# A change to a kernel

A Trainium2 kernel in raw Bass. Each change is traced through the code before it is run; then its result is given, and at the end why.

## The inputs

From the reference program:

~~~python
kernel_name = 'mk_adj_resnorm_d2_adj_r2_ad8cc3'
~~~

The reference program's inputs, by name, type and shape:

~~~text
x: float32 [32, 256, 256]
adj: bool [32, 256, 256]
L0_gnn_gamma: float32 [256]
L0_gnn_beta: float32 [256]
L0_gnn_w_qkv: float32 [1536, 256]
L0_gnn_w_out: float32 [256, 512]
L0_gnn_b_out: float32 [256]
L1_gnn_Wq: float32 [256, 256]
L1_gnn_Wk: float32 [256, 256]
L1_gnn_Wv: float32 [256, 256]
L1_gnn_Wo: float32 [256, 256]
L1_gnn_bo: float32 [256]
~~~

## The kernel

This version passes the check below.

~~~python
from contextlib import ExitStack
import concourse.bass as bass
from concourse import mybir
F32 = mybir.dt.float32
F16 = mybir.dt.float16
U8 = mybir.dt.uint8
ALU = mybir.AluOpType
ACT = mybir.ActivationFunctionType
P = 128
GRAPHS, NODES, EMB = 32, 256, 256
HD = 64
NT = NODES // P
ET = EMB // P
VW = HD + 1
SCALE = HD ** -0.5
BIG = 3.0e38
WSCALE = 64.0
EPS = 1e-5
DMA = 16
INPUT_T, QK, V, ATTN_T, OUT = "input_t", "qk", "v", "attn_t", "out"
ALL = 2 * GRAPHS
FIRST_J, LAST_J = -3, ALL + 1
PEEL = 4
class Layer:
    def __init__(self, index, heads, heads_before, plan):
        self.index, self.heads, self.pairs, self.inner, self.plan = index, heads, heads // 2, heads * HD, plan
        self.first = index * GRAPHS
        self.head_base = heads_before - self.first * heads
LAYER0 = Layer(0, 8, 0,
               [(0, QK, 0, 1), (1, QK, 1, 1), (2, QK, 2, 1), (3, QK, 3, 1), (3, ATTN_T, 0, -1),
                (4, V, 0, 1), (4, ATTN_T, 1, -1), (5, INPUT_T, 0, 2), (6, OUT, 0, -1), (7, V, 1, 1)])
LAYER1 = Layer(1, 4, 8 * GRAPHS,
               [(0, QK, 0, 2), (1, V, 0, 1), (1, INPUT_T, 0, 3), (2, ATTN_T, 0, -1), (2, QK, 1, 2),
                (3, OUT, 0, -1)])
LAYERS = (LAYER0, LAYER1)
TRANSITION = {GRAPHS - 1: [(0, QK, 0, 1), (1, QK, 1, 1), (2, INPUT_T, 0, 2), (3, ATTN_T, 0, -1),
                           (3, ATTN_T, 1, -1), (4, V, 0, 1), (5, OUT, 0, -1), (6, QK, 0, 2), (7, QK, 1, 2),
                           (7, INPUT_T, 0, 3)],
              GRAPHS: [(0, QK, 0, 2), (1, V, 0, 1), (1, INPUT_T, 0, 3), (2, ATTN_T, 0, -1), (2, ATTN_T, 1, -1),
                       (2, QK, 1, 2), (3, OUT, 0, -1)]}
class Iteration:
    def __init__(self, i, u, layer=None):
        self.i, self.u, self.j = i, u, 2 * i + u
        self.fixed = isinstance(self.j, int)
        self.layer = layer or LAYERS[self.j >= GRAPHS]
    def plan(self):
        return TRANSITION.get(self.j, self.layer.plan) if self.fixed else self.layer.plan
    def before(self):
        return iteration_of(self.j - 1) if self.fixed else Iteration(self.i, self.u - 1, self.layer)
def iteration_of(j):
    return Iteration(j // 2, j % 2)
class Graph:
    def __init__(self, it, t):
        self.it, self.t = it, t
        t += it.u
        self.n, self.turn, self.par = 2 * it.i + t, it.i + t // 2, t % 2
        self.live = not it.fixed or 0 <= self.n < ALL
        self.layer = LAYERS[self.n >= GRAPHS] if it.fixed else it.layer
        self.index = self.n - self.layer.first
    def head(self, h):
        return self.n * self.layer.heads + self.layer.head_base + h
    def pair(self, p):
        return self.n * self.layer.pairs + self.layer.head_base // 2 + p
    def after(self, t):
        return Graph(self.it, self.t + t)
    def is_number(self, n):
        return self.it.fixed and self.n == n
def chunk_order():
    order = [(kind, index, it.j + shift) for it in map(iteration_of, range(FIRST_J, LAST_J + 1))
             for _, kind, index, shift in it.plan() if 0 <= it.j + shift < ALL]
    split = [key for key in order if key[0] != OUT]
    return {key: n for n, key in enumerate(order)}, {key: n for n, key in enumerate(split)}
PLACE, SPLIT_PLACE = chunk_order()
def place(kind, index, graph, places=PLACE):
    if graph.it.fixed:
        return places.get((kind, index, graph.n), -1)
    ly, steady = graph.layer, graph.layer.first + 8
    each = places[kind, index, steady + 1] - places[kind, index, steady]
    return each * (graph.n - steady) + places[kind, index, steady]
def through(kind, index, graph):
    return place(kind, index, graph) + 1
class Chunk:
    def __init__(self, it, step, kind, index, shift):
        self.step, self.kind, self.index, self.graph = step, kind, index, Graph(it, shift)
        self.count = place(kind, index, self.graph)
        self.split = place(kind, index, self.graph, SPLIT_PLACE) if kind != OUT else None
        known = self.graph.n if it.fixed else it.layer.first + 8
        self.bank = PLACE.get((kind, index, known), 0) % 2
def chunks(it, step):
    found = [Chunk(it, *entry) for entry in it.plan() if entry[0] == step]
    return [c for c in found if c.graph.live]
def chunks_before(it, step):
    return chunks(it, step - 1) if step else chunks(it.before(), it.before().layer.heads - 1)
def due(count):
    return not isinstance(count, int) or count > 0
def over_graphs(eng, iteration):
    for j in range(FIRST_J, PEEL):
        iteration(iteration_of(j))
    for layer in LAYERS:
        last = layer.first + GRAPHS
        with eng.Fori((layer.first + PEEL) // 2, (last - PEEL) // 2) as i:
            iteration(Iteration(i, 0, layer))
            iteration(Iteration(i, 1, layer))
        for j in range(last - PEEL, min(last + PEEL - 1, LAST_J) + 1):
            iteration(iteration_of(j))
def build(nc, x, adj, gamma, beta, wqkv0, wo0, bo0, wq1, wk1, wv1, wo1, bo1, out):
    with ExitStack() as ctx:
        def sb(name, shape, dtype=F32):
            return ctx.enter_context(nc.sbuf_tensor(name, shape, dtype))
        def psum(name):
            return ctx.enter_context(nc.psum_tensor(name, [P, 512], F32))
        def sem(name):
            return ctx.enter_context(nc.semaphore(name))
        score_ps = [psum(f"score_ps{b}") for b in range(2)]
        probT_ps = [psum(f"probT_ps{b}") for b in range(2)]
        value_ps = [psum(f"value_ps{b}") for b in range(2)]
        work_ps = [psum(f"work_ps{b}") for b in range(2)]
        ident = sb("ident", [P, P])
        eps_t = sb("eps_t", [P, NT])
        minus_half = sb("minus_half", [P, NT])
        minus_one = sb("minus_one", [P, NT])
        gamma_b = sb("gamma_b", [P, EMB])
        beta_b = sb("beta_b", [P, EMB])
        mid = sb("mid", [P, GRAPHS, NT, EMB])
        x_in = [sb(f"x_in{b}", [P, NT, EMB]) for b in range(2)]
        x_res = [sb(f"x_res{b}", [P, NT, EMB]) for b in range(2)]
        adj_in = [sb(f"adj_in{b}", [P, NT, NODES], U8) for b in range(2)]
        mask = [sb(f"mask{b}", [P, NT, NODES]) for b in range(2)]
        normed = sb("normed", [P, NT, EMB])
        scaled = sb("scaled", [P, NT, EMB])
        h_in = [sb(f"h_in{b}", [P, NT, EMB]) for b in range(2)]
        hT_hi = [sb(f"hT_hi{b}", [P, ET, NODES], F16) for b in range(2)]
        hT_lo = [sb(f"hT_lo{b}", [P, ET, NODES], F16) for b in range(2)]
        qk_hi = sb("qk_hi", [P, 4, 2 * NODES], F16)
        qk_lo = sb("qk_lo", [P, 4, 2 * NODES], F16)
        qk_stack = [sb(f"qk_stack{b}", [P, 2, 4, 2 * NODES], F16) for b in range(2)]
        k_swap = [sb(f"k_swap{b}", [P, 2, 4, NODES], F16) for b in range(2)]
        v_hi = [sb(f"v_hi{b}", [P, NT, 8, VW], F16) for b in range(2)]
        v_lo = [sb(f"v_lo{b}", [P, NT, 8, HD], F16) for b in range(2)]
        low_max = sb("low_max", [P, 2, NT])
        prob = [sb(f"prob{b}", [P, NT, NODES]) for b in range(2)]
        probT_hi = [sb(f"probT_hi{b}", [P, NT, NODES], F16) for b in range(2)]
        probT_lo = [sb(f"probT_lo{b}", [P, NT, NODES], F16) for b in range(2)]
        inv_sum = sb("inv_sum", [P, 2, NT, 2])
        attn = [sb(f"attn{b}", [P, NT, 8 * HD]) for b in range(2)]
        attnT_hi = sb("attnT_hi", [P, NT, 4, P], F16)
        attnT_lo = sb("attnT_lo", [P, NT, 4, P], F16)
        y = [sb(f"y{b}", [P, NT, EMB]) for b in range(2)]
        y_out = [sb(f"y_out{b}", [P, NT, EMB]) for b in range(2)]
        class Stats:
            def __init__(self, name):
                self.parts = sb(f"{name}_parts", [P, NT, 6])
                self.mv = sb(f"{name}_mv", [P, NT, 2])
                self.vpe = sb(f"{name}_vpe", [P, NT])
                self.rstd = sb(f"{name}_rstd", [P, NT])
                self.mr = sb(f"{name}_mr", [P, NT])
                self.nmr = sb(f"{name}_nmr", [P, NT])
        class Norm:
            def __init__(self, name, stats):
                self.stats = stats
                self.bn_done = sem(f"{name}_bn_done")
                self.mv_done = sem(f"{name}_mv_done")
                self.vpe_done = sem(f"{name}_vpe_done")
                self.rstd_done = sem(f"{name}_rstd_done")
                self.mr_done = sem(f"{name}_mr_done")
                self.nmr_done = sem(f"{name}_nmr_done")
        class Weights:
            def __init__(self, ly):
                self.w_hi = sb(f"w_hi{ly.index}", [P, ET, 3 * ly.inner], F16)
                self.w_lo = sb(f"w_lo{ly.index}", [P, ET, 3 * ly.inner], F16)
                self.wo_hi = sb(f"wo_hi{ly.index}", [P, ly.pairs, EMB], F16)
                self.wo_lo = sb(f"wo_lo{ly.index}", [P, ly.pairs, EMB], F16)
                self.bias = sb(f"bias{ly.index}", [P, EMB])
        x_loaded = [sem(f"x_loaded{b}") for b in range(2)]
        adj_loaded = [sem(f"adj_loaded{b}") for b in range(2)]
        res_loaded = [sem(f"res_loaded{b}") for b in range(2)]
        stored = [sem(f"stored{b}") for b in range(2)]
        stacked = [sem(f"stacked{half}") for half in range(2)]
        x_norm = Norm("x", Stats("x_stats"))
        y_norm = Norm("y", Stats("y_stats"))
        x_normed, x_scaled, h_ready = sem("x_normed"), sem("x_scaled"), sem("h_ready")
        res_ready = sem("res_ready")
        mask_raw = sem("mask_raw")
        mask_ready = sem("mask_ready")
        finished = sem("finished")
        work_done, work_hi_done, work_read = sem("work_done"), sem("work_hi_done"), sem("work_read")
        scores_done, masked, probs = sem("scores_done"), sem("masked"), sem("probs")
        probT_done, probT_hi_done, probT_lo_done = sem("probT_done"), sem("probT_hi_done"), sem("probT_lo_done")
        values_done = sem("values_done")
        inv_done, attn_done = sem("inv_done"), sem("attn_done")
        qk_weights_loaded, v_weights_loaded = sem("qk_weights_loaded"), sem("v_weights_loaded")
        out_weights_loaded, weights1_loaded = sem("out_weights_loaded"), sem("weights1_loaded")
        affine_loaded, biases_loaded = sem("affine_loaded"), sem("biases_loaded")
        weights_hi, weights_lo = sem("weights_hi"), sem("weights_lo")
        zeroed, constants = sem("zeroed"), sem("constants")
        sp_passed, pool_passed, dve_passed = sem("sp_passed"), sem("pool_passed"), sem("dve_passed")
        weights = [Weights(ly) for ly in LAYERS]
        w0, w1 = weights
        stage0 = mid[:, 20:26].rearrange("p g t e -> p (g t e)").rearrange("p (c n) -> p c n", c=ET)
        stage_o0 = mid[:, 26:28].rearrange("p g t e -> p (g t) e")
        stage1 = mid[:, 28:31].rearrange("p g t e -> p (g t e)").rearrange("p (c n) -> p c n", c=ET)
        stage_o1 = mid[:, 31:32].rearrange("p g t e -> p (g t) e")
        def of_role(array, ly, k):
            return array[:, :, 0:2 * ly.inner].rearrange("p c (r k n) -> p c r k n", k=2, n=P)[:, :, :, k, :]
        def of_pair(array, p):
            return array[:, :, 2 * P * p:2 * P * (p + 1)]
        def of_values(array, ly):
            return array[:, :, 2 * ly.inner:]
        pieces = [(qk_weights_loaded, 2 * ET * DMA, of_pair(stage0, p), of_pair(w0.w_hi, p), of_pair(w0.w_lo, p))
                  for p in range(LAYER0.pairs)]
        pieces += [(v_weights_loaded, DMA, of_values(stage0, LAYER0), of_values(w0.w_hi, LAYER0),
                    of_values(w0.w_lo, LAYER0)),
                   (out_weights_loaded, DMA, stage_o0, w0.wo_hi[:, :, :], w0.wo_lo[:, :, :]),
                   (weights1_loaded, (2 * ET + 2) * DMA, stage1, w1.w_hi[:, :, :], w1.w_lo[:, :, :]),
                   (weights1_loaded, (2 * ET + 2) * DMA, stage_o1, w1.wo_hi[:, :, :], w1.wo_lo[:, :, :])]
        V_PIECE, OUT_PIECE = LAYER0.pairs, LAYER0.pairs + 1
        split_after = {(-2, 4): pieces[:V_PIECE], (-2, 7): pieces[V_PIECE:OUT_PIECE + 1],
                       (-1, 7): pieces[OUT_PIECE + 1:]}
        def pieces_after(it, step):
            return split_after.get((it.j, step), []) if it.fixed else []
        def normed_inputs(it):
            shifts = {-2: [2, 3], -1: []}.get(it.j, [2]) if it.fixed else [2]
            found = [(Graph(it, t), n == 1) for n, t in enumerate(shifts)]
            return [(g, second) for g, second in found if g.live and g.layer is LAYER0]
        def nodes_of(array, g):
            return array[bass.ds(g.index, 1)].rearrange("g (t p) c -> p (g t) c", p=P)
        def mid_of(g):
            return mid[:, bass.ds(g.index, 1)].rearrange("p g t e -> p (g t) e")
        def in_two(ps):
            return ps[:, :].rearrange("p (c n) -> p c n", c=2)
        def in_four(ps):
            return ps[:, :].rearrange("p (r n) -> p r n", n=P)
        def by_head(ps):
            return ps[:, :].rearrange("p (h d) -> p h d", d=HD)
        def v_dest(tile, c):
            flat = tile[:, :, :, :].rearrange("p t h d -> p (t h) d")
            return flat[:, 8 * c:8 * c + 8, 0:HD]
        def v_head(ly, tile, kt, head, width):
            flat = tile[:, :, :, :].rearrange("p t h d -> p (t h) d")
            return flat[:, kt * ly.heads + head, 0:width]
        def attnT_dest(tile, c):
            flat = tile[:, :, :, :].rearrange("p t r n -> p (t r) n")
            return flat[:, 4 * c:4 * c + 4, :]
        def attnT_block(ly, tile, t, pair):
            flat = tile[:, :, :, :].rearrange("p t r n -> p (t r) n")
            return flat[:, t * ly.pairs + pair, :]
        FINISH_STEP, INPUT_NORM_STEP = 2, 3
        block = ctx.enter_context(nc.Block())
        @block.sync
        def _(sp):
            by_row = "(c p) n -> p c n"
            def load_input(g):
                if g.after(-2).layer is LAYER0:
                    if due(g.n - 1):
                        sp.wait_ge(x_normed, g.n - 1)
                else:
                    sp.wait_ge(work_done, through(INPUT_T, 0, g.after(-2)))
                if g.layer is LAYER0:
                    src = nodes_of(x, g)
                else:
                    if g.it.fixed and g.index < GRAPHS:
                        sp.wait_ge(stored[g.par], DMA * (g.index // 2 + 1))
                    src = mid_of(g)
                sp.dma_start(x_in[g.par][:, :, :], src).then_inc(x_loaded[g.par], DMA)
            def stack(g):
                sp.wait_ge(work_read, through(QK, g.layer.pairs - 1, g))
                sp.sem_inc(sp_passed, 1)
                if due(g.after(-1).head(0)):
                    sp.wait_ge(scores_done, g.after(-1).head(0))
                    sp.sem_inc(sp_passed, 1)
                for half in range(2):
                    rows, all_pairs = slice(HD * half, HD * half + HD), slice(0, g.layer.pairs)
                    both, swap = qk_stack[g.par][:, half, all_pairs, :], k_swap[g.par][:, half, all_pairs, :]
                    for dst, src in ((both[0:HD], qk_hi[rows, all_pairs, :]),
                                     (both[HD:P], qk_lo[rows, all_pairs, :]),
                                     (swap[0:HD], qk_lo[rows, all_pairs, NODES:2 * NODES]),
                                     (swap[HD:P], qk_hi[rows, all_pairs, NODES:2 * NODES])):
                        sp.dma_start(dst, src).then_inc(stacked[half], DMA)
            def iteration(it):
                if it.fixed:
                    shifts = [] if it.j < -1 else [3] if it.j < GRAPHS - 1 else [3, 4] if it.j < GRAPHS else [4]
                else:
                    shifts = [3 + it.layer.index]
                for t in shifts:
                    if Graph(it, t).live:
                        load_input(Graph(it, t))
                g = Graph(it, 2)
                if g.live:
                    if due(g.n - 1):
                        sp.wait_ge(mask_raw if g.after(-2).layer is LAYER0 else mask_ready, g.n - 1)
                        sp.sem_inc(sp_passed, 1)
                    sp.dma_start(adj_in[g.par][:, :, :], nodes_of(adj, g)).then_inc(adj_loaded[g.par], DMA)
                g = Graph(it, 0)
                if g.live:
                    if due(g.n - 1):
                        sp.wait_ge(work_read, through(OUT, 0, g.after(-2)))
                    src = nodes_of(x, g) if g.layer is LAYER0 else mid_of(g)
                    sp.dma_start(x_res[g.par][:, :, :], src).then_inc(res_loaded[g.par], DMA)
                projected = [Graph(it, t) for _, kind, index, t in it.plan()
                             if kind == QK and index == Graph(it, t).layer.pairs - 1 and Graph(it, t).live]
                for g in projected[:1]:
                    stack(g)
                g = Graph(it, -2)
                if g.live:
                    if g.is_number(0):
                        sp.wait_ge(weights_lo, len(pieces))
                    sp.wait_ge(finished, g.n + 1)
                    dst = mid_of(g) if g.layer is LAYER0 else nodes_of(out, g)
                    sp.dma_start(dst, y_out[g.par][:, :, :]).then_inc(stored[g.par], DMA)
                for g in projected[1:]:
                    stack(g)
                if it.fixed and it.j == GRAPHS + PEEL - 1:
                    for b in range(2):
                        sp.wait_ge(stored[b], DMA * GRAPHS // 2)
            load_input(Graph(iteration_of(0), 0))
            for k in range(2):
                rows = wqkv0[:, k * LAYER0.inner:(k + 1) * LAYER0.inner]
                for e in range(ET):
                    sp.dma_start(of_role(stage0, LAYER0, k)[:, e],
                                 rows[e * P:(e + 1) * P].rearrange("p (r n) -> p r n", n=P)).then_inc(
                                     qk_weights_loaded, DMA)
            for tile, row in ((gamma_b, gamma), (beta_b, beta)):
                sp.dma_start(tile[:, :], row.partition_broadcast(P)).then_inc(affine_loaded, DMA)
            load_input(Graph(iteration_of(0), 1))
            sp.dma_start(of_values(stage0, LAYER0), wqkv0[:, 2 * LAYER0.inner:].rearrange(by_row, p=P)).then_inc(
                v_weights_loaded, DMA)
            sp.dma_start(stage_o0, wo0.rearrange(by_row, p=P)).then_inc(out_weights_loaded, DMA)
            for tile, row in ((w0.bias, bo0), (w1.bias, bo1)):
                sp.dma_start(tile[:, :], row.partition_broadcast(P)).then_inc(biases_loaded, DMA)
            for k, w in enumerate((wq1, wk1)):
                for e in range(ET):
                    sp.dma_start(of_role(stage1, LAYER1, k)[:, e],
                                 w[e * P:(e + 1) * P].rearrange("p (r n) -> p r n", n=P)).then_inc(weights1_loaded, DMA)
            sp.dma_start(of_values(stage1, LAYER1), wv1.rearrange(by_row, p=P)).then_inc(weights1_loaded, DMA)
            sp.dma_start(stage_o1, wo1.rearrange(by_row, p=P)).then_inc(weights1_loaded, DMA)
            over_graphs(sp, iteration)
            for b in range(2):
                sp.wait_ge(stored[b], DMA * GRAPHS)
        @block.gpsimd
        def _(pool):
            nc.gpsimd.memset(ident[:, :], 0.0).then_inc(zeroed, 1)
            pool.wait_ge(zeroed, 1)
            nc.gpsimd.affine_select(out=ident[:, :], in_=ident[:, :], compare_op=ALU.not_equal, fill=1.0, base=0,
                                    pattern=[[-1, P]], channel_multiplier=1).then_inc(constants, 1)
            nc.gpsimd.memset(eps_t[:, :], EPS).then_inc(constants, 1)
            nc.gpsimd.memset(minus_half[:, :], -0.5).then_inc(constants, 1)
            nc.gpsimd.memset(minus_one[:, :], -1.0).then_inc(constants, 1)
            for b in range(2):
                nc.gpsimd.memset(v_hi[b][:, :, :, HD:VW], 1.0).then_inc(constants, 1)
            pool.wait_ge(constants, 6)
            def normaliser(norm, count):
                st = norm.stats
                nc.gpsimd.tensor_tensor(st.vpe[:, :], st.mv[:, :, 1], eps_t[:, :], ALU.add).then_inc(norm.vpe_done, 1)
                pool.wait_ge(norm.vpe_done, count)
                nc.gpsimd.tensor_tensor(st.rstd[:, :], st.vpe[:, :], minus_half[:, :],
                                        ALU.pow).then_inc(norm.rstd_done, 1)
                pool.wait_ge(norm.rstd_done, count)
                nc.gpsimd.tensor_tensor(st.mr[:, :], st.mv[:, :, 0], st.rstd[:, :],
                                        ALU.mult).then_inc(norm.mr_done, 1)
                pool.wait_ge(norm.mr_done, count)
                nc.gpsimd.tensor_tensor(st.nmr[:, :], st.mr[:, :], minus_one[:, :],
                                        ALU.mult).then_inc(norm.nmr_done, 1)
            def wide(row):
                return row[:, :].unsqueeze(1).broadcast_to([P, NT, EMB])
            def iteration(it):
                g = Graph(it, 1)
                if g.live:
                    pool.wait_ge(adj_loaded[g.par], DMA * (g.turn + 1))
                    if due(g.after(-1).head(0)):
                        pool.wait_ge(masked, g.after(-1).head(0))
                    pool.sem_inc(pool_passed, 1)
                    nc.gpsimd.tensor_scalar(mask[g.par][:, :, :], adj_in[g.par][:, :, :], BIG, BIG,
                                            ALU.mult, ALU.subtract).then_inc(
                                                mask_raw if g.layer is LAYER0 else mask_ready, 1)
                    if g.layer is LAYER0:
                        pool.wait_ge(mask_raw, g.n + 1)
                        pool.sem_inc(pool_passed, 1)
                        nc.gpsimd.affine_select(out=mask[g.par][:, :, :], in_=mask[g.par][:, :, :],
                                                compare_op=ALU.not_equal, fill=0.0, base=0,
                                                pattern=[[P, NT], [-1, NODES]],
                                                channel_multiplier=1).then_inc(mask_ready, 1)
                g = Graph(it, -2)
                if g.live:
                    pool.wait_ge(y_norm.mv_done, g.n + 1)
                    if due(g.n):
                        pool.wait_ge(finished, g.n)
                    normaliser(y_norm, g.n + 1)
                g = Graph(it, 0)
                if g.live:
                    if g.is_number(0):
                        pool.wait_ge(biases_loaded, 2 * DMA)
                    pool.wait_ge(res_loaded[g.par], DMA * (g.turn + 1))
                    nc.gpsimd.tensor_tensor(x_res[g.par][:, :, :], x_res[g.par][:, :, :],
                                            wide(weights[g.layer.index].bias), ALU.add).then_inc(res_ready, 1)
                for g, _ in normed_inputs(it):
                    pool.wait_ge(x_norm.mv_done, g.n + 1)
                    if due(g.n):
                        pool.wait_ge(x_normed, g.n)
                    normaliser(x_norm, g.n + 1)
                    if g.is_number(0):
                        pool.wait_ge(affine_loaded, 2 * DMA)
                    pool.wait_ge(x_normed, g.n + 1)
                    nc.gpsimd.tensor_tensor(scaled[:, :, :], normed[:, :, :], wide(gamma_b),
                                            ALU.mult).then_inc(x_scaled, 1)
                    pool.wait_ge(x_scaled, g.n + 1)
                    if due(g.n - 1):
                        pool.wait_ge(work_done, through(INPUT_T, 0, g.after(-2)))
                    nc.gpsimd.tensor_tensor(h_in[g.par][:, :, :], scaled[:, :, :], wide(beta_b),
                                            ALU.add).then_inc(h_ready, 1)
            over_graphs(pool, iteration)
        @block.scalar
        def _(act):
            def high_part(c):
                g, ps = c.graph, work_ps[c.bank]
                act.wait_ge(work_done, c.count + 1)
                if c.kind == INPUT_T:
                    e = nc.scalar.activation(hT_hi[g.par][:, :, :], in_two(ps), ACT.Copy)
                elif c.kind == QK:
                    if c.index == 0 and due(g.n):
                        for half in range(2):
                            act.wait_ge(stacked[half], 4 * DMA * g.n)
                    e = nc.scalar.activation(qk_hi[:, c.index, :], ps[:, :], ACT.Copy, scale=1 / WSCALE)
                elif c.kind == V:
                    if due(g.after(-1).head(0)):
                        act.wait_ge(values_done, g.after(-1).head(0))
                    e = nc.scalar.activation(v_dest(v_hi[g.par], c.index), by_head(ps), ACT.Copy,
                                             scale=1 / WSCALE)
                else:
                    e = nc.scalar.activation(attnT_dest(attnT_hi, c.index), in_four(ps), ACT.Copy)
                e.then_inc(work_hi_done, 1)
            def iteration(it):
                g, last, older = (Graph(it, t) for t in (0, -1, -2))
                for h in range(it.layer.heads):
                    b = h % 2
                    for c in chunks_before(it, h):
                        if c.kind != OUT:
                            high_part(c)
                    gt = g if h >= 1 else last
                    if gt.live:
                        n = g.head(h) - 1
                        act.wait_ge(probT_done, n + 1)
                        if due(n - 1):
                            act.wait_ge(values_done, n - 1)
                        nc.scalar.activation(probT_hi[1 - b][:, :, :], in_two(probT_ps[1 - b]),
                                             ACT.Copy).then_inc(probT_hi_done, 1)
                    if g.live:
                        n = g.head(h)
                        act.wait_ge(masked, n + 1)
                        if due(n - 1):
                            act.wait_ge(probT_done, n - 1)
                        for qt in range(NT):
                            e = nc.scalar.activation(prob[b][:, qt, :],
                                                     score_ps[b][:, qt * NODES:(qt + 1) * NODES],
                                                     ACT.Exp, bias=low_max[:, b, qt:qt + 1], scale=-1.0)
                        e.then_inc(probs, 1)
                    if h == FINISH_STEP and older.live:
                        act.wait_ge(y_norm.nmr_done, older.n + 1)
                        if due(older.turn):
                            act.wait_ge(stored[older.par], DMA * older.turn)
                        for t in range(NT):
                            e = nc.scalar.activation(y_out[older.par][:, t, :], y[older.par][:, t, :], ACT.Identity,
                                                     bias=y_norm.stats.nmr[:, t:t + 1], scale=y_norm.stats.rstd[:, t:t + 1])
                        e.then_inc(finished, 1)
                    for ahead, second in normed_inputs(it):
                        if h == (7 if second else INPUT_NORM_STEP):
                            act.wait_ge(x_norm.nmr_done, ahead.n + 1)
                            if due(ahead.n):
                                act.wait_ge(x_scaled, ahead.n)
                            for t in range(NT):
                                e = nc.scalar.activation(normed[:, t, :], x_in[ahead.par][:, t, :], ACT.Identity,
                                                         bias=x_norm.stats.nmr[:, t:t + 1],
                                                         scale=x_norm.stats.rstd[:, t:t + 1])
                            e.then_inc(x_normed, 1)
                    for loaded, count, stage, hi, _ in pieces_after(it, h):
                        act.wait_ge(loaded, count)
                        nc.scalar.activation(hi, stage, ACT.Copy, scale=WSCALE).then_inc(weights_hi, 1)
            over_graphs(act, iteration)
        @block.vector
        def _(dve):
            def partial_statistics(norm, tile):
                for t in range(NT):
                    e = nc.vector.bn_stats(norm.stats.parts[:, t, :], tile[:, t, :])
                e.then_inc(norm.bn_done, 1)
            def mean_and_variance(norm, count):
                st = norm.stats
                if due(count - 1):
                    dve.wait_ge(norm.nmr_done, count - 1)
                dve.wait_ge(norm.bn_done, count)
                dve.sem_inc(dve_passed, 1)
                for t in range(NT):
                    e = nc.vector.bn_aggr(st.mv[:, t, :], st.parts[:, t, :])
                e.then_inc(norm.mv_done, 1)
            def low_part(c):
                g, ps = c.graph, work_ps[c.bank]
                dve.wait_ge(work_hi_done, c.split + 1)
                if c.kind == INPUT_T:
                    e = nc.vector.tensor_tensor(hT_lo[g.par][:, :, :], in_two(ps), hT_hi[g.par][:, :, :], ALU.subtract)
                elif c.kind == QK:
                    e = nc.vector.scalar_tensor_tensor(out=qk_lo[:, c.index, :], in0=ps[:, :], scalar=1 / WSCALE,
                                                       in1=qk_hi[:, c.index, :], op0=ALU.mult, op1=ALU.subtract)
                elif c.kind == V:
                    flat = v_lo[g.par][:, :, :, :].rearrange("p t h d -> p (t h) d")
                    e = nc.vector.scalar_tensor_tensor(out=flat[:, 8 * c.index:8 * c.index + 8, :], in0=by_head(ps),
                                                       scalar=1 / WSCALE, in1=v_dest(v_hi[g.par], c.index),
                                                       op0=ALU.mult, op1=ALU.subtract)
                else:
                    e = nc.vector.tensor_tensor(attnT_dest(attnT_lo, c.index), in_four(ps),
                                                attnT_dest(attnT_hi, c.index), ALU.subtract)
                e.then_inc(work_read, 1)
            def residual(c):
                g = c.graph
                dve.wait_ge(work_done, c.count + 1)
                dve.wait_ge(res_ready, g.n + 1)
                if due(g.n - 1):
                    dve.wait_ge(finished, g.n - 1)
                nc.vector.scalar_tensor_tensor(out=y[g.par][:, :, :], in0=in_two(work_ps[c.bank]),
                                               scalar=1 / WSCALE, in1=x_res[g.par][:, :, :],
                                               op0=ALU.mult, op1=ALU.add).then_inc(work_read, 1)
                dve.wait_ge(work_read, c.count + 1)
                partial_statistics(y_norm, y[g.par])
            def iteration(it):
                g, nxt, last = (Graph(it, t) for t in (0, 1, -1))
                for h in range(it.layer.heads):
                    b = h % 2
                    before = chunks_before(it, h)
                    for c in before:
                        if c.kind == OUT:
                            residual(c)
                        else:
                            low_part(c)
                    gt = g if h >= 1 else last
                    if gt.live:
                        n = g.head(h) - 1
                        dve.wait_ge(probT_hi_done, n + 1)
                        nc.vector.tensor_tensor(probT_lo[1 - b][:, :, :], in_two(probT_ps[1 - b]),
                                                probT_hi[1 - b][:, :, :], ALU.subtract).then_inc(probT_lo_done, 1)
                    gv, pair = (g, (h - 2) // 2) if h >= 2 else (last, last.layer.pairs - 1)
                    pair_complete = h % 2 == 1 and gv.live
                    if pair_complete:
                        k = gv.pair(pair)
                        done = value_ps[pair % 2][:, 0:2 * NT * VW].rearrange("p (t h d) -> p t h d", t=NT, h=2)
                        dve.wait_ge(values_done, 2 * k + 2)
                        nc.vector.reciprocal(inv_sum[:, pair % 2], done[:, :, :, HD]).then_inc(inv_done, 1)
                    gs, hs = (g, h + 1) if h + 1 < it.layer.heads else (nxt, 0)
                    if gs.live:
                        if hs == 0:
                            dve.wait_ge(mask_ready, gs.n + 1)
                        dve.wait_ge(scores_done, g.head(h) + 2)
                        dve.sem_inc(dve_passed, 1)
                        for qt in range(NT):
                            sc = score_ps[1 - b][:, qt * NODES:(qt + 1) * NODES]
                            e = nc.vector.tensor_tensor_reduce(sc, sc, mask[gs.par][:, qt, :], -SCALE, BIG,
                                                               ALU.add, ALU.min, low_max[:, 1 - b, qt:qt + 1])
                        e.then_inc(masked, 1)
                    if pair_complete:
                        dve.wait_ge(inv_done, k + 1)
                        if due(gv.n - 1) and pair == 0:
                            old = gv.after(-2)
                            dve.wait_ge(work_done, through(ATTN_T, old.layer.pairs // 2 - 1, old))
                        dst = attn[gv.par][:, :, pair * P:(pair + 1) * P].rearrange("p t (h d) -> p t h d", h=2)
                        nc.vector.tensor_tensor(dst, done[:, :, :, 0:HD],
                                                inv_sum[:, pair % 2].unsqueeze(3).broadcast_to([P, NT, 2, HD]),
                                                ALU.mult).then_inc(attn_done, 1)
                    for c in before:
                        if c.kind == OUT:
                            mean_and_variance(y_norm, c.graph.n + 1)
                    for ahead, second in normed_inputs(it):
                        if h == (3 if second else 1):
                            if second:
                                dve.wait_ge(x_norm.mv_done, ahead.n)
                            dve.wait_ge(x_loaded[ahead.par], DMA * (ahead.turn + 1))
                            partial_statistics(x_norm, x_in[ahead.par])
                        if h == (3 if second else 2):
                            mean_and_variance(x_norm, ahead.n + 1)
                    for _, _, stage, hi, lo in pieces_after(it, h):
                        dve.wait_ge(weights_hi, [piece[2] is stage for piece in pieces].index(True) + 1)
                        nc.vector.scalar_tensor_tensor(out=lo, in0=stage, scalar=WSCALE, in1=hi,
                                                       op0=ALU.mult, op1=ALU.subtract).then_inc(weights_lo, 1)
            over_graphs(dve, iteration)
        @block.tensor
        def _(pe):
            def split_product(dst, terms):
                mms = [(a, b) for lhi, llo, rhi, rlo in terms for a, b in ((lhi, rhi), (lhi, rlo), (llo, rhi))]
                for n, (a, b) in enumerate(mms):
                    m = nc.tensor.matmul(dst, a, b, start=n == 0, stop=n == len(mms) - 1)
                return m
            def input_transposed(c):
                g, ps = c.graph, work_ps[c.bank]
                if g.layer is LAYER0:
                    src = h_in[g.par]
                    pe.wait_ge(h_ready, g.n + 1)
                else:
                    src = x_in[g.par]
                    pe.wait_ge(x_loaded[g.par], DMA * (g.turn + 1))
                for t in range(NT):
                    for e in range(ET):
                        at = e * NODES + t * P
                        m = nc.tensor.transpose(ps[:, at:at + P], src[:, t, e * P:(e + 1) * P], ident[:, :])
                return m
            def queries_keys(c):
                w = weights[c.graph.layer.index]
                for k in range(2):
                    at = (2 * c.index + k) * P
                    m = split_product(work_ps[c.bank][:, k * NODES:(k + 1) * NODES],
                                      [(w.w_hi[:, e, at:at + P], w.w_lo[:, e, at:at + P],
                                        hT_hi[c.graph.par][:, e, :], hT_lo[c.graph.par][:, e, :]) for e in range(ET)])
                return m
            def values_projected(c):
                ly, w = c.graph.layer, weights[c.graph.layer.index]
                tiles = [c.index] if ly is LAYER0 else range(NT)
                for k, t in enumerate(tiles):
                    m = split_product(work_ps[c.bank][:, k * ly.inner:(k + 1) * ly.inner],
                                      [(hT_hi[c.graph.par][:, e, t * P:(t + 1) * P], hT_lo[c.graph.par][:, e, t * P:(t + 1) * P],
                                        w.w_hi[:, e, 2 * ly.inner:], w.w_lo[:, e, 2 * ly.inner:])
                                       for e in range(ET)])
                return m
            def attention_transposed(c):
                ly = c.graph.layer
                if c.index == 0:
                    pe.wait_ge(attn_done, c.graph.pair(ly.pairs))
                for k in range(4):
                    t, pair = divmod(4 * c.index + k, ly.pairs)
                    m = nc.tensor.transpose(work_ps[c.bank][:, k * P:(k + 1) * P],
                                            attn[c.graph.par][:, t, pair * P:(pair + 1) * P], ident[:, :])
                return m
            def output_product(c):
                ly, w = c.graph.layer, weights[c.graph.layer.index]
                for t in range(NT):
                    m = split_product(work_ps[c.bank][:, t * EMB:(t + 1) * EMB],
                                      [(attnT_block(ly, attnT_hi, t, p), attnT_block(ly, attnT_lo, t, p),
                                        w.wo_hi[:, p, :], w.wo_lo[:, p, :]) for p in range(ly.pairs)])
                return m
            def work(c):
                if due(c.count - 1):
                    pe.wait_ge(work_read, c.count - 1)
                if c.graph.is_number(0) and c.kind in (QK, V, OUT):
                    pe.wait_ge(weights_lo, {QK: c.index, V: V_PIECE, OUT: OUT_PIECE}[c.kind] + 1)
                if c.graph.is_number(GRAPHS) and c.kind == QK:
                    pe.wait_ge(weights_lo, len(pieces))
                if c.kind == INPUT_T:
                    m = input_transposed(c)
                elif c.kind == QK:
                    if c.index == 0:
                        pe.wait_ge(work_read, through(INPUT_T, 0, c.graph))
                    m = queries_keys(c)
                elif c.kind == V:
                    m = values_projected(c)
                elif c.kind == ATTN_T:
                    m = attention_transposed(c)
                else:
                    pe.wait_ge(work_read, through(ATTN_T, c.graph.layer.pairs // 2 - 1, c.graph))
                    m = output_product(c)
                m.then_inc(work_done, 1)
            def scores(g, h):
                n = g.head(h)
                if h < 2:
                    pe.wait_ge(stacked[h], 4 * DMA * (g.n + 1))
                if due(n - 1):
                    pe.wait_ge(probs, n - 1)
                for qt in range(NT):
                    dst = score_ps[h % 2][:, qt * NODES:(qt + 1) * NODES]
                    stack, swap = qk_stack[g.par][:, h % 2, h // 2, :], k_swap[g.par][:, h % 2, h // 2, :]
                    q = stack[:, qt * P:(qt + 1) * P]
                    nc.tensor.matmul(dst, q, stack[:, NODES:], start=True, stop=False)
                    m = nc.tensor.matmul(dst, q, swap, start=False, stop=True)
                m.then_inc(scores_done, 1)
            def transpose_probs(g, h):
                n, b = g.head(h), h % 2
                pe.wait_ge(probs, n + 1)
                if due(n - 1):
                    pe.wait_ge(probT_lo_done, n - 1)
                for qt in range(NT):
                    for kt in range(NT):
                        at = kt * NODES + qt * P
                        m = nc.tensor.transpose(probT_ps[b][:, at:at + P], prob[b][:, qt, kt * P:(kt + 1) * P],
                                                ident[:, :])
                m.then_inc(probT_done, 1)
            def values(g, h):
                ly, n, b, pair = g.layer, g.head(h), h % 2, h // 2
                pe.wait_ge(probT_lo_done, n + 1)
                if h % 2 == 0:
                    k = g.pair(pair)
                    if due(k - 1):
                        pe.wait_ge(attn_done, k - 1)
                for qt in range(NT):
                    at = (qt * 2 + h % 2) * VW
                    dst = value_ps[pair % 2][:, at:at + VW]
                    for kt in range(NT):
                        p_hi = probT_hi[b][:, kt, qt * P:(qt + 1) * P]
                        p_lo = probT_lo[b][:, kt, qt * P:(qt + 1) * P]
                        nc.tensor.matmul(dst, p_hi, v_head(ly, v_hi[g.par], kt, h, VW), start=kt == 0, stop=False)
                        nc.tensor.matmul(dst[:, 0:HD], p_hi, v_head(ly, v_lo[g.par], kt, h, HD),
                                         start=False, stop=False)
                        m = nc.tensor.matmul(dst, p_lo, v_head(ly, v_hi[g.par], kt, h, VW),
                                             start=False, stop=kt == NT - 1)
                m.then_inc(values_done, 1)
            def iteration(it):
                g, nxt, last = (Graph(it, t) for t in (0, 1, -1))
                for h in range(it.layer.heads):
                    gt, ht = (g, h - 1) if h >= 1 else (last, last.layer.heads - 1)
                    if gt.live:
                        transpose_probs(gt, ht)
                    gs, hs = (g, h + 1) if h + 1 < it.layer.heads else (nxt, 0)
                    if gs.live:
                        scores(gs, hs)
                    gv, hv = (g, h - 2) if h >= 2 else (last, last.layer.heads - 2 + h)
                    if gv.live:
                        values(gv, hv)
                    for c in chunks(it, h):
                        work(c)
            pe.wait_ge(constants, 6)
            over_graphs(pe, iteration)
def kernel(x, adj, L0_gnn_gamma, L0_gnn_beta, L0_gnn_w_qkv, L0_gnn_w_out, L0_gnn_b_out,
           L1_gnn_Wq, L1_gnn_Wk, L1_gnn_Wv, L1_gnn_Wo, L1_gnn_bo):
    import numpy as np
    import concourse.bacc as bacc
    from concourse.bass_utils import run_bass_kernel_spmd
    given = [("x", x), ("adj", adj), ("gamma", L0_gnn_gamma), ("beta", L0_gnn_beta),
             ("wqkv0", np.asarray(L0_gnn_w_qkv).T), ("wo0", np.asarray(L0_gnn_w_out).T), ("bo0", L0_gnn_b_out),
             ("wq1", L1_gnn_Wq), ("wk1", L1_gnn_Wk), ("wv1", L1_gnn_Wv), ("wo1", L1_gnn_Wo), ("bo1", L1_gnn_bo)]
    nc = bacc.Bacc("TRN2", target_bir_lowering=False, num_devices=1)
    arrays, args = {}, []
    for name, a in given:
        a = np.ascontiguousarray(a)
        arrays[f"in_{name}"] = a
        args.append(nc.dram_tensor(f"in_{name}", a.shape, mybir.dt.from_np(a.dtype), kind="ExternalInput").ap())
    out = nc.dram_tensor("out", (GRAPHS, NODES, EMB), F32, kind="ExternalOutput").ap()
    build(nc, *args, out)
    got = run_bass_kernel_spmd(nc, [arrays], core_ids=[0])
    return got.results[0]["out"]
~~~

## The check

Each version is built for the chip and then run in the instruction-level simulator with its race detector on. The run must end, and the outputs must be finite and agree with the reference within bounds. A version can fail by a data race, a semaphore race, a deadlock, NaN or inf, wrong values, a read of memory that it has not written, or a refusal by the build. The simulator fills memory that was never written with NaN and refuses most reads of bytes that still belong to an earlier tile.

## Change 1, to the kernel above

~~~diff
--- before.py
+++ after.py
@@ -175,7 +175,7 @@
         adj_loaded = [sem(f"adj_loaded{b}") for b in range(2)]
         res_loaded = [sem(f"res_loaded{b}") for b in range(2)]
         stored = [sem(f"stored{b}") for b in range(2)]
-        stacked = [sem(f"stacked{half}") for half in range(2)]
+        stacked = [[sem(f"stacked{b}_{half}") for half in range(2)] for b in range(2)]
         x_norm = Norm("x", Stats("x_stats"))
         y_norm = Norm("y", Stats("y_stats"))
         x_normed, x_scaled, h_ready = sem("x_normed"), sem("x_scaled"), sem("h_ready")
@@ -232,6 +232,8 @@
             return ps[:, :].rearrange("p (r n) -> p r n", n=P)
         def by_head(ps):
             return ps[:, :].rearrange("p (h d) -> p h d", d=HD)
+        def qk_place(g, pair):
+            return pair + (LAYER1.pairs * g.par if g.layer is LAYER1 else 0)
         def v_dest(tile, c):
             flat = tile[:, :, :, :].rearrange("p t h d -> p (t h) d")
             return flat[:, 8 * c:8 * c + 8, 0:HD]
@@ -269,13 +271,14 @@
                     sp.wait_ge(scores_done, g.after(-1).head(0))
                     sp.sem_inc(sp_passed, 1)
                 for half in range(2):
-                    rows, all_pairs = slice(HD * half, HD * half + HD), slice(0, g.layer.pairs)
-                    both, swap = qk_stack[g.par][:, half, all_pairs, :], k_swap[g.par][:, half, all_pairs, :]
-                    for dst, src in ((both[0:HD], qk_hi[rows, all_pairs, :]),
-                                     (both[HD:P], qk_lo[rows, all_pairs, :]),
-                                     (swap[0:HD], qk_lo[rows, all_pairs, NODES:2 * NODES]),
-                                     (swap[HD:P], qk_hi[rows, all_pairs, NODES:2 * NODES])):
-                        sp.dma_start(dst, src).then_inc(stacked[half], DMA)
+                    rows, to = slice(HD * half, HD * half + HD), slice(0, g.layer.pairs)
+                    at = slice(qk_place(g, 0), qk_place(g, g.layer.pairs))
+                    both, swap = qk_stack[g.par][:, half, to, :], k_swap[g.par][:, half, to, :]
+                    for dst, src in ((both[0:HD], qk_hi[rows, at, :]),
+                                     (both[HD:P], qk_lo[rows, at, :]),
+                                     (swap[0:HD], qk_lo[rows, at, NODES:2 * NODES]),
+                                     (swap[HD:P], qk_hi[rows, at, NODES:2 * NODES])):
+                        sp.dma_start(dst, src).then_inc(stacked[g.par][half], DMA)
             def iteration(it):
                 if it.fixed:
                     shifts = [] if it.j < -1 else [3] if it.j < GRAPHS - 1 else [3, 4] if it.j < GRAPHS else [4]
@@ -416,10 +419,11 @@
                 if c.kind == INPUT_T:
                     e = nc.scalar.activation(hT_hi[g.par][:, :, :], in_two(ps), ACT.Copy)
                 elif c.kind == QK:
-                    if c.index == 0 and due(g.n):
+                    old = g.after(-1 if g.layer is LAYER0 or g.is_number(GRAPHS) else -2)
+                    if c.index == 0 and due(old.turn + 1):
                         for half in range(2):
-                            act.wait_ge(stacked[half], 4 * DMA * g.n)
-                    e = nc.scalar.activation(qk_hi[:, c.index, :], ps[:, :], ACT.Copy, scale=1 / WSCALE)
+                            act.wait_ge(stacked[old.par][half], 4 * DMA * (old.turn + 1))
+                    e = nc.scalar.activation(qk_hi[:, qk_place(g, c.index), :], ps[:, :], ACT.Copy, scale=1 / WSCALE)
                 elif c.kind == V:
                     if due(g.after(-1).head(0)):
                         act.wait_ge(values_done, g.after(-1).head(0))
@@ -496,8 +500,9 @@
                 if c.kind == INPUT_T:
                     e = nc.vector.tensor_tensor(hT_lo[g.par][:, :, :], in_two(ps), hT_hi[g.par][:, :, :], ALU.subtract)
                 elif c.kind == QK:
-                    e = nc.vector.scalar_tensor_tensor(out=qk_lo[:, c.index, :], in0=ps[:, :], scalar=1 / WSCALE,
-                                                       in1=qk_hi[:, c.index, :], op0=ALU.mult, op1=ALU.subtract)
+                    at = qk_place(g, c.index)
+                    e = nc.vector.scalar_tensor_tensor(out=qk_lo[:, at, :], in0=ps[:, :], scalar=1 / WSCALE,
+                                                       in1=qk_hi[:, at, :], op0=ALU.mult, op1=ALU.subtract)
                 elif c.kind == V:
                     flat = v_lo[g.par][:, :, :, :].rearrange("p t h d -> p (t h) d")
                     e = nc.vector.scalar_tensor_tensor(out=flat[:, 8 * c.index:8 * c.index + 8, :], in0=by_head(ps),
@@ -654,7 +659,7 @@
             def scores(g, h):
                 n = g.head(h)
                 if h < 2:
-                    pe.wait_ge(stacked[h], 4 * DMA * (g.n + 1))
+                    pe.wait_ge(stacked[g.par][h], 4 * DMA * (g.turn + 1))
                 if due(n - 1):
                     pe.wait_ge(probs, n - 1)
                 for qt in range(NT):
~~~

### Trace

1. The hunks in order.
 - Hunk 1: `stacked` grows from two semaphores to four, indexed `[parity][half]`.
 - Hunk 2: `qk_place(g, pair)` is new. It returns `pair` in layer 0 and `pair + 2 * g.par` in layer 1.
 - Hunk 3: `stack` reads `qk_hi`/`qk_lo` at `at`, writes `qk_stack`/`k_swap` at `to`, and increments `stacked[g.par][half]`.
 - Hunk 4: ACT's wait before writing `qk_hi` now names `old`, which is g-1 in layer 0 and for graph 32, else g-2. The write goes to `qk_place`.
 - Hunk 5: DVE's `qk_lo` write and its `qk_hi` read use the same place.
 - Hunk 6: PE waits on `stacked[g.par][h]` for `4 * DMA * (g.turn + 1)`.

2. Names and shapes. `stacked0_0` to `stacked1_1` are distinct names. Two more semaphores on a list of about sixty stay below the 256 on the core, of which some are reserved. No SBUF or PSUM tensor grows. `par` is `t % 2` after `t += it.u`, a Python int even inside `Fori`, so slices and list indices stay concrete. In layer 0 `at` is 0:4 and `to` is 0:4. In layer 1 with par 0 they are 0:2 and 0:2; with par 1 they are 2:4 and 0:2. `qk_hi` has four places, so 2:4 is in bounds and the DMA shapes match. The destination is still indexed by pair, and `scores` reads `h // 2`, which is 0 or 1 in layer 1. These agree.

3. Who writes what `stack` reads? Graph 33 (par 1): ACT writes places 2 and 3, DVE writes `qk_lo` there, and `stack` reads 2:4. Graph 34 (par 0) uses 0 and 1 throughout. Layer 0 uses 0 to 3 as before. Writer, second reader and DMA all use the same function, so no unwritten place is read.

4. Counts. Each graph issues four DMAs per half, each adding 16: 64 on `stacked[par][half]`. `turn` is `it.i + t // 2` with `n = 2 * it.i + t`, hence `n // 2`. Graph 0 gives 64 on parity 0, graph 1 gives 64 on parity 1, graph 2 gives 128 on parity 0. PE waits 64, 64, 128. Graph 31: turn 15, wait 1024, sixteen odd graphs. Graph 32: turn 16, wait 1088, seventeen even graphs. Graph 63: turn 31, wait 2048, thirty-two odd graphs. All are reached exactly.

5. ACT's wait, layer 0. Graph 0: `old.turn` is -1, so `due(0)` is false and nothing is awaited. Graph 1: old is 0, wait 64 on parity 0. Graph 2: old is 1, wait 64 on parity 1. In the loop `turn` is symbolic, `due` is true, and `after(-1)` re-adds `it.u` once because `self.t` holds the raw shift. With `Iteration(i, 0)` and shift 1: g is 2i+1, old is 2i, turn i, wait 64(i+1) on parity 0. This is the same protection as the old single count.

6. The layer boundary. Could graph 33 overwrite places that graph 31 still feeds to a DMA? Graph 31 filled places 0 to 3. Graph 32 waits for its predecessor, as `is_number(GRAPHS)` selects -1: `stacked[1]` at 1024, both halves, so all reads of graph 31 have landed before 0 and 1 are rewritten. Graph 33 takes -2, again graph 31, with 1024 before places 2 and 3. Graph 34 waits for 32: `stacked[0]` at 1088. Is `is_number` reliable for graph 32? Its QK chunks come from fixed iteration 31, `(0, QK, 0, 1)` and `(1, QK, 1, 1)`. The layer-1 loop covers j 36 to 59 with shift 2, graphs 38 to 61, so 32 never arises there.

7. Only index 0 waits. For graph 33, index 0 is at step 6 and index 1 at step 7 of iteration 31; the latter is handled at step 0 of 32 through `chunks_before`. ACT meets index 0 first, and its wait covers both places. DVE writes `qk_lo` only after `dve.wait_ge(work_hi_done, c.split + 1)`, which follows ACT's write and hence its wait. The `qk_lo` bytes are thus ordered behind the older DMAs as well.

8. In layer 1 stacks of g and g+1 may now be in flight together. The skill's DMA page warns that two DMAs in flight on one semaphore may satisfy a count before the earlier has landed. Do they share one? Graph g uses `stacked[g.par]`, graph g+1 the other parity. Graph g+2 shares with g, but `stack(g+2)` first waits for `work_read` of its last QK chunk. That follows DVE, which follows ACT's wait for all of graph g's 64 on both halves. So the previous batch on each semaphore is complete before the next begins.

9. Is PE's wait ordered before the next increments? `stack(g+2)` waits `scores_done >= g.after(-1).head(0)`, the head base of g+1, meaning every head of g has scored. PE has by then passed both `stacked[g.par][0]` and `[1]`. ACT's wait on the old graph is also before the next batch: in layer 0, g waits on g-1's semaphore and its next batch is g+1's, whose QK work comes later on ACT. At the boundary, both graph 32 and graph 33 wait on `stacked[1]` at 1024; the next batch there is `stack(33)`, behind ACT's work for 33.

10. Destination buffers. `qk_stack[g.par]` was last read by scores of g-2, finished by the same `scores_done` wait. Its earlier DMA writes were awaited by PE at heads 0 and 1. With the predecessor wait gone in layer 1, g and g+1 write different parity tensors. Sources are disjoint byte ranges. PSUM `work_ps` release still goes through `work_read`, and SP's `sem_inc` guards are unchanged.

11. Deadlock. ACT waits for a graph one older in layer 1 from 33 on, and for the same graph elsewhere. SP's order `projected[:1]`, store, `projected[1:]` is untouched. In iteration 31 `stack(33)` needs `scores_done` of 256, all layer-0 heads, and `work_read` of its index 1. PE's path to those waits needs only `stack(32)`, issued earlier on SP. No new edge points forward.

12. Weighing. No wait loses its matching count and no operand changes engine or partition range. The riskiest new access is ACT's write into `qk_hi` places 2 and 3 while graph 32's DMAs may be reading 0 and 1, with graph 31 the last reader of 2 and 3. It is closed by `act.wait_ge(stacked[old.par][half], 4 * DMA * (old.turn + 1))` with old = 31. The forecast is that the version passes.

Verdict before the run: it passes the check (chance of passing: 94 in 100).

### Result

The version passed the check.

## Why change 1 passed

A near version failed with a semaphore race:

~~~text
SemaphoreRace: SP (I-380) increments semaphore 109:stacked1 from 2112 to 2128 and is not ordered after PE (I-7991)'s wait for it >= 2112, which can be met by SP (I-366) (incremented it to 2064), SP (I-367) (incremented it to 2080), SP (I-368) (incremented it to 2096), SP (I-369) (incremented it to 2112) and also by SP (I-367) (incremented it to 2080), SP (I-368) (incremented it to 2096), SP (I-369) (incremented it to 2112) and this update: on hardware the wait may pass after either.
~~~

From that version to this one:

~~~diff
--- before.py
+++ after.py
@@ -176,5 +176,5 @@
         res_loaded = [sem(f"res_loaded{b}") for b in range(2)]
         stored = [sem(f"stored{b}") for b in range(2)]
-        stacked = [sem(f"stacked{half}") for half in range(2)]
+        stacked = [[sem(f"stacked{b}_{half}") for half in range(2)] for b in range(2)]
         x_norm = Norm("x", Stats("x_stats"))
         y_norm = Norm("y", Stats("y_stats"))
@@ -279,5 +279,5 @@
                                      (swap[0:HD], qk_lo[rows, at, NODES:2 * NODES]),
                                      (swap[HD:P], qk_hi[rows, at, NODES:2 * NODES])):
-                        sp.dma_start(dst, src).then_inc(stacked[half], DMA)
+                        sp.dma_start(dst, src).then_inc(stacked[g.par][half], DMA)
             def iteration(it):
                 if it.fixed:
@@ -420,8 +420,8 @@
                     e = nc.scalar.activation(hT_hi[g.par][:, :, :], in_two(ps), ACT.Copy)
                 elif c.kind == QK:
-                    copied = g.n if g.layer is LAYER0 or g.is_number(GRAPHS) else g.n - 1
-                    if c.index == 0 and due(copied):
+                    old = g.after(-1 if g.layer is LAYER0 or g.is_number(GRAPHS) else -2)
+                    if c.index == 0 and due(old.turn + 1):
                         for half in range(2):
-                            act.wait_ge(stacked[half], 4 * DMA * copied)
+                            act.wait_ge(stacked[old.par][half], 4 * DMA * (old.turn + 1))
                     e = nc.scalar.activation(qk_hi[:, qk_place(g, c.index), :], ps[:, :], ACT.Copy, scale=1 / WSCALE)
                 elif c.kind == V:
@@ -660,5 +660,5 @@
                 n = g.head(h)
                 if h < 2:
-                    pe.wait_ge(stacked[h], 4 * DMA * (g.n + 1))
+                    pe.wait_ge(stacked[g.par][h], 4 * DMA * (g.turn + 1))
                 if due(n - 1):
                     pe.wait_ge(probs, n - 1)
~~~

The easiest place to break is the stack of graph 33, issued while graph 32's copies for half 1 may still be in flight. `qk_place` gives odd graphs of layer 1 places 2 and 3, so ACT's wait for graph 33 goes back only to graph 31. SP's own `scores_done` wait there is 256, which is layer 0's heads and none of graph 32's. What keeps it right is `.then_inc(stacked[g.par][half], DMA)`: graph 32 counts on parity 0, graph 33 on parity 1.

In the near version both counted on `stacked[half]`. PE's wait for graph 32 is 64 × 33 = 2112. ACT's wait for graph 33 was `4 * DMA * copied` with copied = 32, or 2048. So the next DMA on `stacked1`, graph 33's first (from 2112 to 2128), can stand in for graph 32's first, I-366, and the message says the wait "may pass after either".

Now PE waits for 1088 on parity 0. The next increments there are graph 34's. They follow `work_read`, hence ACT's wait for graph 32's full 1088 on both halves, and `scores_done` covering all of graph 32's heads, so PE's wait has passed.

The rule, that no later increment may stand in for an awaited one, comes from the message. The Trainium skill's DMA page says the same: one semaphore per in-flight slot. The stale read on a chip is not run.

The trace in hindsight. The forecast was right. Step 8 decided it: it asked whether two batches in flight share a semaphore, and closed this through `work_read` and ACT's wait for the older graph of the same parity. Step 9 added that PE's wait precedes the next increments. Recounted: graph 31 waits for 1024, graph 32 for 1088, graph 63 for 2048; `stack(33)` needs `scores_done` of 256; the layer-1 loop's shift 2 covers graphs 38 to 61. All agree with the code. The pass settles, for the checker, the doubts over place reuse at the layer boundary and over a new wait cycle.

To carry over. When a change lets two batches of DMAs be in flight together, check that they do not count on one semaphore on which a wait counts the first batch alone, and that each batch waits for the previous batch on its own semaphore or for that batch's waiters before it increments.
